# A change to a kernel

A Trainium2 kernel in raw Bass. Each change is traced through the code before it is run; then its result is given, and at the end why.

## The inputs

From the reference program:

~~~python
kernel_name = 'mk_pixart_seq_d2_seqx_r2_0ed7fa'
~~~

The reference program's inputs, by name, type and shape:

~~~text
x: float32 [8, 224, 512]
cond_1024: float32 [8, 512]
ctx_1024: float32 [8, 750, 512]
L0_xcond_ln1_w: float32 [1024, 512]
L0_xcond_ln1_b: float32 [1024]
L0_xcond_ln2_w: float32 [1024, 512]
L0_xcond_ln2_b: float32 [1024]
L0_xcond_ln3_w: float32 [1024, 512]
L0_xcond_ln3_b: float32 [1024]
L0_xcond_qkv_w: float32 [1536, 512]
L0_xcond_sa_out_w: float32 [512, 512]
L0_xcond_q_w: float32 [512, 512]
L0_xcond_k_w: float32 [512, 512]
L0_xcond_v_w: float32 [512, 512]
L0_xcond_ca_out_w: float32 [512, 512]
L0_xcond_ffn_w1: float32 [2048, 512]
L0_xcond_ffn_b1: float32 [2048]
L0_xcond_ffn_w2: float32 [512, 2048]
L0_xcond_ffn_b2: float32 [512]
L1_xcond_W_mod: float32 [512, 3072]
L1_xcond_b_mod: float32 [3072]
L1_xcond_W_qkv: float32 [512, 1536]
L1_xcond_b_qkv: float32 [1536]
L1_xcond_W_proj: float32 [512, 512]
L1_xcond_b_proj: float32 [512]
L1_xcond_W_qc: float32 [512, 512]
L1_xcond_b_qc: float32 [512]
L1_xcond_W_kvc: float32 [512, 1024]
L1_xcond_b_kvc: float32 [1024]
L1_xcond_W_cproj: float32 [512, 512]
L1_xcond_b_cproj: float32 [512]
L1_xcond_W_mlp1: float32 [512, 2048]
L1_xcond_b_mlp1: float32 [2048]
L1_xcond_W_mlp2: float32 [2048, 512]
L1_xcond_b_mlp2: float32 [512]
~~~

## The kernel

This version passes the check below. Parts that the changes do not touch are left out, as marked.

~~~python
from contextlib import ExitStack
import numpy as np
import concourse.bass as bass
from concourse import mybir
F32 = mybir.dt.float32
F32R = mybir.dt.float32r
BF16 = mybir.dt.bfloat16
ALU = mybir.AluOpType
ACT = mybir.ActivationFunctionType
AX = mybir.AxisListType
B, N, D = 8, 224, 512
NC = 750
H, HD = 16, 32
FF = 2048
P = 128
KT = D // P
TT, TP = 2, 112
HG = P // HD
NG = H // HG
SCALE = HD ** -0.5
STACK = 3 * HD
STACKM = STACK + 2
CHUNK = 1024
SWAP = [(i + HD // 2) % HD for i in range(HD)]
CREDIT = 16
class Tally:
    def __init__(self, sem):
        self.sem, self.base, self.per = sem, CREDIT, 0
    def at(self, rnd, n):
        return rnd * self.per + (self.base + n)
class Signals:
    def __init__(self, nc, ctx):
        def new(name):
            self.all[name] = Tally(ctx.enter_context(nc.semaphore(name)))
            return self.all[name]
# ... lines 36 to 53 left out
        self.stack_in0 = new("stack_in0")
        self.stack_in1 = new("stack_in1")
        self.x_out = new("x_out")
        self.two_waits = new("two_waits")
        self.stats = new("stats")
        self.ln_var = new("ln_var")
# ... lines 60 to 66 left out
        self.wk_free = new("wk_free")
# ... lines 68 to 73 left out
        self.f_flat = new("f_flat")
        self.f_hi = new("f_hi")
        self.f_lo = new("f_lo")
        self.max_full = new("max_full")
        self.max_free = new("max_free")
        self.m_top = new("m_top")
        self.m_ready = new("m_ready")
        self.shift_full = new("shift_full")
        self.shift_free = new("shift_free")
        self.s_full = new("s_full")
        self.s_free = new("s_free")
        self.av_done = new("av_done")
        self.e_sum = new("e_sum")
        self.sum_done = new("sum_done")
# ... lines 88 to 100 left out
    def plan(self, **per):
        for tally in self.all.values():
            tally.per = 0
        for name, n in per.items():
            self.all[name].per = n
    def close(self, once, rounds):
        for name, tally in self.all.items():
            tally.base += tally.per * (1 if name in once else rounds)
            tally.per = 0
ONCE = ("w_raw0", "w_raw1", "w_hi", "w_lo", "c_in", "const")
def f32(ap):
    return ap.bitcast(F32)
def three_passes(pe, out, w_hi, w_lo, x_hi, x_lo, first, last):
    pe.matmul(out, w_hi, x_hi, start=first, stop=False)
    pe.matmul(out, w_hi, x_lo, start=False, stop=False)
    return pe.matmul(out, w_lo, x_hi, start=False, stop=last)
def weight_chunks(w, hi, lo):
    rows, cols = w.shape
    wv = w.rearrange("(k p) n -> p k n", p=P)
    step = next(c for c in (CHUNK, 768, 512) if cols % c == 0)
    return [(wv[:, k, c:c + step], hi[:, k, c:c + step], lo[:, k, c:c + step])
            for k in range(rows // P) for c in range(0, cols, step)]
def weights_sync(sp, s, chunks, stage):
    for i, (raw, _, _) in enumerate(chunks):
        if i >= 2:
            sp.wait_ge(s.w_lo.sem, s.w_lo.at(0, i - 1))
        sp.dma_start(stage[:, i % 2, 0:raw.shape[1]], raw).then_inc((s.w_raw0, s.w_raw1)[i % 2].sem, 16)
def weights_scalar(act, s, chunks, stage):
    for i, (raw, hi, _) in enumerate(chunks):
        act.wait_ge((s.w_raw0, s.w_raw1)[i % 2].sem, (s.w_raw0, s.w_raw1)[i % 2].at(0, 16 * (i // 2 + 1)))
        act.activation(hi, stage[:, i % 2, 0:raw.shape[1]], ACT.Copy).then_inc(s.w_hi.sem, 1)
def weights_vector(dve, s, chunks, stage):
    for i, (raw, hi, lo) in enumerate(chunks):
        dve.wait_ge(s.w_hi.sem, s.w_hi.at(0, i + 1))
        dve.tensor_tensor(lo, stage[:, i % 2, 0:raw.shape[1]], f32(hi), ALU.subtract).then_inc(s.w_lo.sem, 1)
def weights_plan(chunks):
    n = len(chunks)
    return dict(w_raw0=16 * ((n + 1) // 2), w_raw1=16 * (n // 2), w_hi=n, w_lo=n)
def modulation(nc, s, t, io):
# ... lines 140 to 143 left out
    NV = len(chunks)
    with ExitStack() as ctx:
        def sb(name, shape, dt=F32):
            return ctx.enter_context(nc.sbuf_tensor(name, shape, dt))
# ... lines 148 to 151 left out
        ps_rows = ctx.enter_context(nc.psum_tensor("ps_rows", [B, 2, D], F32))
        ps_vec = ctx.enter_context(nc.psum_tensor("ps_vec", [P, NV, KT, B], F32))
# ... lines 154 to 175 left out
        def _(act):
            act.wait_ge(s.c_in.sem, s.c_in.at(0, 96))
            act.activation(cond[:, 1], cond[:, 1], ACT.Silu).then_inc(s.c_silu.sem, 1)
# ... lines 179 to 197 left out
        def _(dve):
            dve.wait_ge(s.c_in.sem, s.c_in.at(0, 96))
            for i in range(NV):
                dve.wait_ge(s.tr_full.sem, s.tr_full.at(0, i + 1))
                dve.tensor_tensor(rows[:, i, :], ps_rows[:, i % 2, :], bias[:, i, :], ALU.add).then_inc(s.tr_free.sem, 1)
            dve.wait_ge(s.mod_rows.sem, s.mod_rows.at(0, 1))
            for ln, sc, sh in ((0, 0, 1), (1, 2, 3), (2, 4, 5), (3, 7, 6), (5, 10, 9)):
                dve.tensor_scalar(t.mod[:, ln, 0], ps_vec[:, sc], 1.0, None, ALU.add)
                dve.tensor_copy(t.mod[:, ln, 1], ps_vec[:, sh])
            dve.memset(t.mod[:, 4, 0], 1.0)
            dve.memset(t.mod[:, 4, 1], 0.0)
            dve.drain()
        @block.gpsimd
        def _(pool):
            constants(pool, s, t)
    s.close((), 1)
CONSTS = 8
# ... lines 215 to 227 left out
def ln_vector_stats(dve, s, rnd, x, st, mv, tiles, pad, stats, var):
    for i in range(tiles):
        dve.bn_stats(st[:, i, :], x[:, i, :]).then_inc(stats.sem, 1)
    dve.wait_ge(stats.sem, stats.at(rnd, tiles))
    dve.tensor_copy(pad[:, 0:1], pad[:, 1:2])
    for i in range(tiles):
        dve.bn_aggr(mv[:, i, :], st[:, i, :]).then_inc(var.sem, 1)
def ln_pool_rstd(pool, s, rnd, mv, rs, eps, nh, tiles, var, rstd):
    pool.wait_ge(var.sem, var.at(rnd, tiles))
    pool.wait_ge(rstd.sem, rstd.at(rnd, 0))
    pool.tensor_tensor(rs[:, 0, :], mv[:, :, 1], eps, ALU.add).then_inc(rstd.sem, 1)
    pool.wait_ge(rstd.sem, rstd.at(rnd, 1))
    pool.tensor_tensor(rs[:, 1, :], rs[:, 0, :], nh, ALU.pow).then_inc(rstd.sem, 1)
def ln_vector_apply(dve, s, rnd, x, mv, rs, tiles, rstd, ready):
    dve.wait_ge(rstd.sem, rstd.at(rnd, 2))
    for i in range(tiles):
        dve.tensor_scalar(x[:, i, :], x[:, i, :], mv[:, i, 0:1], rs[:, 1, i:i + 1],
                          ALU.subtract, ALU.mult).then_inc(ready.sem, 1)
class Attention:
    def __init__(self, cross, layer):
        self.cross, self.layer = cross, layer
# ... lines 249 to 251 left out
        self.pairs = self.tiles // 2
        self.kcols = [(0, 376), (376, 750)] if cross else [(0, N)]
        self.fu = len(self.kcols) + 1
        self.mu = HG * (2 if cross else 1)
        self.gs = 1 if cross else 2
        self.fills = NG // self.gs // 2
        self.rope = layer == 0
        order = [("ctx", i) for i in range(8 if cross else 0)] + [("x", i) for i in range(2)]
# ... lines 260 to 262 left out
        cut = self.gs * self.fu
        self.front = order + f[:cut] + v + f[cut:]
        self.work = list(self.front)
        self.steps = [self.step(g) for g in range(NG)]
        for st in self.steps:
            self.work += [w for w in st if w[0] == "f"]
        self.work += [("y", i) for i in range(TT)]
        self.index = {w: i for i, w in enumerate(self.work)}
        assert len(self.work) % 2 == 0
        self.fn = {w: i for i, w in enumerate(w for w in self.work if w[0] == "f")}
    def step(self, g):
        m = [("m", g + 1, u) for u in range(self.mu)] if g + 1 < NG else []
        f = [("f", g + 2, u) for u in range(self.fu)] if self.cross and g + 2 < NG else []
        out = []
        for c in range(self.pairs):
            for j in range(HG):
                out.append(("s", g, c, j))
                if m and (not self.cross or j != 3):
                    out.append(m.pop(0))
            if c >= 1:
                out.append(("a", g, c - 1))
                if f:
                    out.append(f.pop(0))
        out += m + f
        if g + 1 < NG:
            out.append(("t", g + 1, 0))
        out.append(("a", g, self.pairs - 1))
        if g + 1 < NG:
            out.append(("t", g + 1, 1))
        out.append(("o", g))
        return out
    def first(self):
        return [("m", 0, u) for u in range(self.mu)] + [("t", 0, 0), ("t", 0, 1)]
    def events(self):
        return self.front + self.first() + [e for st in self.steps for e in st] + [("y", i) for i in range(TT)]
def attention_phase(nc, s, t, io, cross, layer, x_src, x_dst):
# ... lines 299 to 302 left out
    with ExitStack() as ctx:
        def sb(name, shape, dt=F32):
            return ctx.enter_context(nc.sbuf_tensor(f"{pre}{layer}_{name}", shape, dt))
        def psum(name, shape):
            return ctx.enter_context(nc.psum_tensor(f"{pre}{layer}_ps_{name}", shape, F32))
        names = dict(k="wk", q="wq", v="wv", o="wo")
        W = {}
# ... lines 310 to 323 left out
        stt, mv, rs = sb("st", [P, 8, 6]), sb("mv", [P, 8, 2]), sb("rs", [P, 2, 8])
# ... lines 325 to 339 left out
        fa, fs = sb("fa", [P, 2, wid]), sb("fs", [P, 2, wid]) if a.rope else None
# ... lines 341 to 343 left out
        mx, mhl = sb("mx", [TP, HG, TT]), sb("mhl", [TP, HG, TT, 2], BF16)
        mhf = sb("mhf", [TP, HG, TT])
        pt = sb("pt", [a.kp, 2, HG, 2, N])
        es = sb("es", [a.kp, HG, N])
# ... lines 348 to 355 left out
        ps_max = psum("max", [P, 2, 512])
# ... lines 357 to 359 left out
        def kstack(g, j, rows, c0, c1):
            if cross:
                return kst[0:rows, g % 2, j, c0:c1]
            return st2[0:rows, g // 2, 0, j, g % 2, c0:c1]
        def qstack(g, j, rows, c0, c1):
            if cross:
                return qst[0:rows, g % 2, j, c0:c1]
            return st2[0:rows, g // 2, 1, j, g % 2, c0:c1]
        def e_count(cs):
            g, c = divmod(cs, a.pairs)
            per = 2 * a.pairs - 1
            return g * per + (2 * c - 1 if c > 0 else 0)
        def f_width(u):
            return a.kcols[u][1] - a.kcols[u][0] if u < len(a.kcols) else N
        def f_dst(g, u, half):
            isq = u == a.fu - 1
            if not cross:
                return src[:, g // 2, 2 * isq + half, g % 2, :]
            return qsrc[:, half, :] if isq else ksrc[:, half, a.kcols[u][0]:a.kcols[u][1]]
        slots = 2
        dmas = 24 if cross else 12
# ... lines 381 to 384 left out
        s.plan(**weights_plan(chunks), x_in=16, res_in=16, ctx_in=16 * cross, gate_in=16 * gated,
             stack_in0=16 * dmas * a.fills, stack_in1=16 * dmas * a.fills, x_out=16,
# ... lines 387 to 392 left out
             m_top=NG, m_ready=NG, e_sum=NG * (2 * a.pairs - 1),
# ... lines 394 to 399 left out
        def _(sp):
# ... lines 401 to 417 left out
            with sp.Fori(0, B) as b:
                sp.wait_ge(s.wk_full.sem, s.wk_full.at(b, a.index[("x", 1)] + 1 - len(a.work)))
                sp.dma_start(xa[:], xv[b]).then_inc(s.x_in.sem, 16)
                if cross:
                    sp.wait_ge(s.wk_full.sem, s.wk_full.at(b, a.index[("ctx", 7)] + 1 - len(a.work)))
                    sp.dma_start(craw[:], io["ctx"][b].rearrange("(t p) d -> p t d", p=125)).then_inc(s.ctx_in.sem, 16)
                if gated:
                    sp.wait_ge(s.y_gate.sem, s.y_gate.at(b, 0))
                    sp.dma_start(gate[:], io["gates"][0, b].partition_broadcast(TP)).then_inc(s.gate_in.sem, 16)
                sp.wait_ge(s.x_out.sem, s.x_out.at(b, 0))
                sp.dma_start(res[:], xv[b]).then_inc(s.res_in.sem, 16)
                order = [0, 1, 2, 3] if cross else [0, 1]
                for i in order:
                    last_f = a.fn[("f", i if cross else 2 * i + 1, a.fu - 1)]
                    groups_done = i - 1 if cross else 2 * i - 2
                    sp.wait_ge(s.f_lo.sem, s.f_lo.at(b, last_f + 1))
                    sp.sem_inc(s.two_waits.sem, 1)
                    sp.wait_ge(s.s_full.sem, s.s_full.at(b, groups_done * HG * a.pairs))
                    sem = (s.stack_in0, s.stack_in1)[i % 2].sem
                    for j in range(HG):
                        r = slice(HD * j, HD * (j + 1))
                        if cross:
                            for row, kh, qh in ((0, 0, 0), (1, 0, 1), (2, 1, 0)):
                                to = slice(HD * row, HD * (row + 1))
                                sp.dma_start(f32(kst[to, i % 2, j, :]), f32(ksrc[r, kh, :])).then_inc(sem, 16)
                                sp.dma_start(f32(qst[to, i % 2, j, :]), f32(qsrc[r, qh, :])).then_inc(sem, 16)
                        else:
                            for row, kind in ((0, slice(0, 4, 2)), (1, slice(0, 4, 3)), (2, slice(1, 3, 1))):
                                to = slice(HD * row, HD * (row + 1))
                                sp.dma_start(f32(st2[to, i, :, j].rearrange("p a g n -> p a (g n)")),
                                             f32(src[r, i, kind].rearrange("p a g n -> p a (g n)"))).then_inc(sem, 16)
                sp.wait_ge(s.wk_free.sem, s.wk_free.at(b, len(a.work)))
                sp.dma_start(yv[b], res[:]).then_inc(s.x_out.sem, 16)
            sp.wait_ge(s.x_out.sem, s.x_out.at(B, 0))
        @block.tensor
        def _(pe):
            pe.wait_ge(s.w_lo.sem, s.w_lo.at(0, nchunks))
            pe.wait_ge(s.const.sem, s.const.at(0, 2))
            def batch(b):
                def bank(w):
                    i = a.index[w]
                    pe.wait_ge(s.wk_free.sem, s.wk_free.at(b, i - 1))
                    return wk[:, i % 2, :]
                def scores(g, c, j):
                    i = (g * a.pairs + c) * HG + j
                    if c == 0 and j in (0, 2):
                        pe.wait_ge(s.shift_free.sem, s.shift_free.at(b, 2 * g + j // 2 + 1))
                    pe.wait_ge(s.s_free.sem, s.s_free.at(b, i - 1))
                    for k in range(2):
                        kt = 2 * c + k
                        mm = pe.matmul(ps_s[0:a.kp, i % 2, k * N:(k + 1) * N],
                                       kstack(g, j, STACKM, kt * a.kp, (kt + 1) * a.kp),
                                       qstack(g, j, STACKM, 0, N), start=True, stop=True)
                    mm.then_inc(s.s_full.sem, 1)
                def values(g, c):
                    i = g * a.pairs + c
                    if c == 0:
                        pe.wait_ge(s.a_flat.sem, s.a_flat.at(b, g))
                    pe.wait_ge(s.s_free.sem, s.s_free.at(b, (i + 1) * HG))
                    for k in range(2):
                        for j in range(HG):
                            kt = 2 * c + k
                            h = g * HG + j
                            mm = pe.matmul(ps_o[HD * j:HD * (j + 1), 0:N], vt[:, kt, HD * h:HD * (h + 1)],
                                           pt[:, i % 2, j, k, :], start=(kt == 0), stop=(kt == a.tiles - 1))
                    mm.then_inc(s.av_done.sem, 1)
                def sums(g):
                    pe.wait_ge(s.e_sum.sem, s.e_sum.at(b, (g + 1) * (2 * a.pairs - 1)))
                    for j in range(HG):
                        mm = pe.matmul(ps_o[HD * j:HD * (j + 1), N:2 * N], t.ones[0:a.kp, 0:HD], es[:, j, :],
                                       start=True, stop=True)
                    mm.then_inc(s.sum_done.sem, 1)
                def maxima(g, u):
                    i = g * a.mu + u
                    if u == 0:
                        fill = (g // 2 if cross else 0) + 1
                        pe.wait_ge((s.stack_in0, s.stack_in1)[g % 2 if cross else g // 2].sem, (s.stack_in0, s.stack_in1)[g % 2 if cross else g // 2].at(b, 16 * dmas * fill))
                    if cross:
                        j, q = u // 2, u % 2
                        pe.wait_ge(s.max_free.sem, s.max_free.at(b, i))
                        for n, c0 in enumerate((0, NC - 376)):
                            mm = pe.matmul(ps_max[0:TP, n, 0:376], qstack(g, j, STACK, q * TP, (q + 1) * TP),
                                           kstack(g, j, STACK, c0, c0 + 376), start=True, stop=True)
                    else:
                        pe.wait_ge(s.max_free.sem, s.max_free.at(b, i - 1))
                        for q in range(TT):
                            mm = pe.matmul(ps_max[0:TP, i % 2, q * N:(q + 1) * N],
                                           qstack(g, u, STACK, q * TP, (q + 1) * TP),
                                           kstack(g, u, STACK, 0, N), start=True, stop=True)
                    mm.then_inc(s.max_full.sem, 1)
                def shifts(g, half):
                    if half == 0:
                        pe.wait_ge(s.m_ready.sem, s.m_ready.at(b, g + 1))
                    pe.wait_ge(s.shift_free.sem, s.shift_free.at(b, 2 * g + half))
                    for j in (2 * half, 2 * half + 1):
                        for q in range(TT):
                            c0 = (j % 2) * N + q * TP
                            mm = pe.matmul(ps_shift[STACK:STACKM, c0:c0 + TP], mhl[:, j, q, :],
                                           t.ident_bf[0:TP, 0:TP], start=True, stop=True)
                    mm.then_inc(s.shift_full.sem, 1)
                for e in a.events():
                    kind = e[0]
# ... lines 520 to 545 left out
                            pe.wait_ge(s.wk_free.sem, s.wk_free.at(b, a.index[("ctx", 7)] + 1))
# ... lines 547 to 557 left out
                        pe.wait_ge(s.wk_free.sem, s.wk_free.at(b, a.index[("ctx", 7)] + 1)) if cross else pe.wait_ge(s.xm_lo.sem, s.xm_lo.at(b, KT))
# ... lines 559 to 590 left out
        def _(dve):
# ... lines 592 to 596 left out
            def batch(b):
# ... lines 598 to 604 left out
                for e in a.events():
# ... lines 606 to 615 left out
                    elif kind == "x":
                        for kk in range(2):
                            k = 2 * e[1] + kk
                            dve.wait_ge(s.xm_lo.sem, s.xm_lo.at(b, k - 1))
                            dve.tensor_scalar(xm[:, k % 2, :], fr[:, kk * N:(kk + 1) * N],
                                                   t.mod[:, ln, 0, k, bass.ds(b, 1)], t.mod[:, ln, 1, k, bass.ds(b, 1)],
                                                   ALU.mult, ALU.add).then_inc((s.xm_ready, s.wk_free)[kk].sem, 1)
                    elif kind == "f":
                        _, g, u = e
                        n = a.fn[e]
                        isq = u == a.fu - 1
                        w = f_width(u)
                        c0 = 0 if isq else a.kcols[u][0]
                        dve.wait_ge(s.f_lo.sem, s.f_lo.at(b, n - 1))
                        if a.rope:
                            dve.tensor_tensor(fa[:, n % 2, 0:w], fr[:, 0:w], cos[:, c0:c0 + w], ALU.mult).then_inc(s.f_cos.sem, 1)
                            dve.stream_shuffle(fs[:, n % 2, 0:w], fr[:, 0:w], SWAP).then_inc(s.wk_free.sem, 1)
                        else:
                            bias = (bq if isq else bk)[:, g:g + 1]
                            dve.tensor_scalar(fa[:, n % 2, 0:w], fr[:, 0:w], bias, None, ALU.add).then_inc(s.wk_free.sem, 1)
                    elif kind == "v":
# ... lines 637 to 641 left out
                        else:
                            op = dve.tensor_copy(vt[:, i, :], fr[0:a.kp, :])
                        op.then_inc(s.wk_free.sem, 1)
                    elif kind == "m":
                        _, g, u = e
                        i = g * a.mu + u
                        dve.wait_ge(s.max_full.sem, s.max_full.at(b, i + 1))
                        if u == 0:
                            dve.wait_ge(s.m_ready.sem, s.m_ready.at(b, g))
                        if cross:
                            dve.tensor_reduce(mx[:, u // 2, u % 2:u % 2 + 1], ps_max[0:TP, :, 0:376], AX.XY,
                                              ALU.max).then_inc(s.max_free.sem, 1)
                        else:
                            dve.tensor_reduce(mx[:, u, :], ps_max[0:TP, i % 2, 0:2 * N].rearrange("p (a n) -> p a n", a=2),
                                              AX.X, ALU.max).then_inc(s.max_free.sem, 1)
                        if u == a.mu - 1:
                            dve.wait_ge(s.max_free.sem, s.max_free.at(b, i + 1))
                            dve.wait_ge(s.shift_full.sem, s.shift_full.at(b, 2 * g))
                            dve.tensor_copy(mhl[:, :, :, 0], mx[:]).then_inc(s.m_top.sem, 1)
                            dve.wait_ge(s.m_top.sem, s.m_top.at(b, g + 1))
                            dve.tensor_tensor(mhl[:, :, :, 1], mx[:], mhl[:, :, :, 0], ALU.subtract).then_inc(s.m_ready.sem, 1)
                    elif kind == "o":
                        g = e[1]
                        dve.wait_ge(s.sum_done.sem, s.sum_done.at(b, g + 1))
                        dve.wait_ge(s.a_lo.sem, s.a_lo.at(b, g))
                        dve.reciprocal(rec[:], ps_o[:, N:2 * N]).then_inc(s.a_rec.sem, 1)
# ... lines 668 to 688 left out
        def _(act):
            weights_scalar(act, s, chunks, stage)
            def batch(b):
                for e in a.events():
# ... lines 693 to 701 left out
                    elif kind == "x":
                        for kk in range(2):
# ... lines 704 to 706 left out
                            else:
                                act.wait_ge(s.wk_free.sem, s.wk_free.at(b, a.index[e] + 1))
                            act.activation(xh[:, k, :], xm[:, k % 2, :], ACT.Copy).then_inc(s.xm_hi.sem, 1)
                    elif kind == "f":
                        _, g, u = e
                        n = a.fn[e]
                        if u == 0:
                            if cross:
                                prev = g - 1 if g else 3
                                act.wait_ge((s.stack_in0, s.stack_in1)[prev % 2].sem, (s.stack_in0, s.stack_in1)[prev % 2].at(b, 16 * dmas * (prev // 2 + 1) - (0 if g else 16 * dmas * a.fills)))
                            elif g % 2 == 0:
                                act.wait_ge((s.stack_in0, s.stack_in1)[g // 2].sem, (s.stack_in0, s.stack_in1)[g // 2].at(b, 0))
                        act.wait_ge(s.f_flat.sem, s.f_flat.at(b, n + 1)) if a.rope else act.wait_ge(s.wk_free.sem, s.wk_free.at(b, a.index[e] + 1))
                        act.activation(f_dst(g, u, 0), fa[:, n % 2, 0:f_width(u)], ACT.Copy).then_inc(s.f_hi.sem, 1)
                    elif kind == "t":
                        _, g, half = e
                        act.wait_ge(s.shift_full.sem, s.shift_full.at(b, 2 * g + half + 1))
                        q = qst[STACK:STACKM, g % 2, 2 * half:2 * half + 2, :] if cross else \
                            st2[STACK:STACKM, g // 2, 1, 2 * half:2 * half + 2, g % 2, :]
                        act.activation(q, ps_shift[STACK:STACKM, 0:2 * N].rearrange("p (a n) -> p a n", a=2),
                                       ACT.Copy).then_inc(s.shift_free.sem, 1)
                    elif kind == "s":
                        _, g, c, j = e
                        cs = g * a.pairs + c
                        i = cs * HG + j
                        act.wait_ge(s.s_full.sem, s.s_full.at(b, i + 1))
                        if j == 0:
                            act.wait_ge(s.av_done.sem, s.av_done.at(b, cs - 1))
                            act.wait_ge(s.e_sum.sem, s.e_sum.at(b, e_count(cs - 1)))
                        act.activation(pt[:, cs % 2, j, :, :],
                                       ps_s[0:a.kp, i % 2, 0:2 * N].rearrange("p (a n) -> p a n", a=2),
                                       ACT.Exp, scale=SCALE).then_inc(s.s_free.sem, 1)
                    elif kind == "o":
                        g = e[1]
# ... lines 741 to 745 left out
        def _(pool):
            def batch(b):
# ... lines 748 to 751 left out
                for e in a.events():
                    kind = e[0]
                    if kind == "x":
                        for kk in range(2):
                            k = 2 * e[1] + kk
                            pool.wait_ge(s.xm_hi.sem, s.xm_hi.at(b, k + 1))
                            pool.tensor_tensor(xl[:, k, :], xm[:, k % 2, :], f32(xh[:, k, :]), ALU.subtract).then_inc(s.xm_lo.sem, 1)
                    elif kind == "f":
                        _, g, u = e
                        n = a.fn[e]
# ... lines 762 to 764 left out
                        if a.rope:
                            pool.wait_ge(s.wk_free.sem, s.wk_free.at(b, a.index[e] + 1))
                            pool.tensor_tensor(fs[:, n % 2, 0:w], fs[:, n % 2, 0:w], sin[:, c0:c0 + w], ALU.mult).then_inc(s.f_sin.sem, 1)
                            pool.wait_ge(s.f_sin.sem, s.f_sin.at(b, n + 1))
                            pool.tensor_tensor(fa[:, n % 2, 0:w], fa[:, n % 2, 0:w], fs[:, n % 2, 0:w], ALU.add).then_inc(s.f_flat.sem, 1)
                        pool.wait_ge(s.f_hi.sem, s.f_hi.at(b, n + 1))
                        pool.tensor_tensor(f_dst(g, u, 1), fa[:, n % 2, 0:w], f32(f_dst(g, u, 0)), ALU.subtract).then_inc(s.f_lo.sem, 1)
                    elif kind == "a":
                        _, g, c = e
                        cs = g * a.pairs + c
                        pool.wait_ge(s.s_free.sem, s.s_free.at(b, (cs + 1) * HG))
                        tile = [pt[:, cs % 2, :, k, :] for k in range(2)]
                        n = g * (2 * a.pairs - 1) + (2 * c - 1 if c else 0)
                        if c == 0:
                            pool.wait_ge(s.sum_done.sem, s.sum_done.at(b, g))
                            pool.tensor_tensor(es[:], tile[0], tile[1], ALU.add).then_inc(s.e_sum.sem, 1)
                        else:
                            for k in range(2):
                                pool.wait_ge(s.e_sum.sem, s.e_sum.at(b, n + k))
                                pool.tensor_tensor(es[:], es[:], tile[k], ALU.add).then_inc(s.e_sum.sem, 1)
                    elif kind == "o":
                        g = e[1]
                        pool.wait_ge(s.a_hi.sem, s.a_hi.at(b, g + 1))
                        pool.tensor_tensor(al[:, g, :], af[:], f32(ah[:, g, :]), ALU.subtract).then_inc(s.a_lo.sem, 1)
            with pool.Fori(0, B) as b:
                batch(b)
    s.close(ONCE, B)
def feed_forward(nc, s, t, io, layer, x_src, x_dst):
    ln = 3 * layer + 2
    PB = 2
    T4 = PB * TT
    M = PB * N
    FC = FF // P
    gated = layer == 1
    LAG = 2
    HS = 3
    with ExitStack() as ctx:
        def sb(name, shape, dt=F32):
            return ctx.enter_context(nc.sbuf_tensor(f"f{layer}_{name}", shape, dt))
# ... lines 804 to 808 left out
        stt, mv, rs = sb("st", [TP, T4, 6]), sb("mv", [TP, T4, 2]), sb("rs", [TP, 2, T4])
# ... lines 810 to 817 left out
        ps_u = ctx.enter_context(nc.psum_tensor(f"f{layer}_u", [P, 3, 512], F32))
        ps_t = ctx.enter_context(nc.psum_tensor(f"f{layer}_t", [P, 512], F32))
        ps_y = ctx.enter_context(nc.psum_tensor(f"f{layer}_y", [P, T4, 512], F32))
        R = B // PB
# ... lines 822 to 855 left out
                def up(f):
                    pe.wait_ge(s.g_flat.sem, s.g_flat.at(r, f - 2))
                    for k in range(KT):
                        c = slice(f * P, (f + 1) * P)
                        mm = three_passes(pe, ps_u[:, f % 3, 0:M], w1[0][:, k, c], w1[1][:, k, c],
                                          xh[:, k, :], xl[:, k, :], k == 0, k == KT - 1)
                    mm.then_inc(s.up_full.sem, 1)
                def down(f):
                    pe.wait_ge(s.g_lo.sem, s.g_lo.at(r, f + 1))
                    if f == 0:
                        pe.wait_ge(s.y_ready.sem, s.y_ready.at(r, 0))
                    for i in range(T4):
                        c = slice(i * TP, (i + 1) * TP)
                        mm = three_passes(pe, ps_y[0:TP, i, :], hh[:, f % HS, c], hl[:, f % HS, c],
                                          w2[0][:, f, :], w2[1][:, f, :], f == 0, f == FC - 1)
                        if f == FC - 1:
                            mm.then_inc(s.y_full.sem, 1)
                    if f < FC - 1:
                        mm.then_inc(s.down_done.sem, 1)
# ... lines 875 to 929 left out
        def _(pool):
            with pool.Fori(0, R) as r:
                ln_pool_rstd(pool, s, r, mv, rs, t.eps[0:TP, layer, 0:T4], t.neghalf[0:TP, 0:T4], T4, s.ln_var, s.rstd)
                for k in range(KT):
                    pool.wait_ge(s.xm_hi.sem, s.xm_hi.at(r, k + 1))
                    pool.tensor_tensor(xl[:, k, :], xm[:, k % 2, :], f32(xh[:, k, :]), ALU.subtract).then_inc(s.xm_lo.sem, 1)
    s.close(ONCE, R)
class Tables:
    def __init__(self, nc, ctx):
        def sb(name, shape, dt=F32):
            return ctx.enter_context(nc.sbuf_tensor(name, shape, dt))
        self.ident = sb("ident", [P, P])
        self.ident_bf = sb("ident_bf", [P, P], BF16)
        self.ones = sb("ones", [P, HD])
        self.neghalf = sb("neghalf", [P, 8])
        self.eps = sb("eps", [P, 2, 8])
        self.pad = sb("pad", [P, 2])
        self.mod = sb("mod", [P, 6, 2, KT, B])
# ... lines 948 to 953 left out
            def _(sp):
                for x in s.all.values():
                    sp.sem_inc(x.sem, CREDIT)
# ... lines 957 to 963 left out
def rope_tables():
    half = HD // 2
    inv = (np.float32(1.0) / np.float32(10000.0) ** (np.arange(half, dtype=np.float32) / np.float32(half))).astype(np.float32)
    ang = (np.arange(NC, dtype=np.float32)[:, None] * inv[None, :]).astype(np.float32)
    c, s = np.cos(ang).T.astype(np.float32), np.sin(ang).T.astype(np.float32)
    return np.tile(np.concatenate([c, c]), (HG, 1)), np.tile(np.concatenate([-s, s]), (HG, 1))
def kernel(**inputs):
# ... lines 971 to 993 left out
    io = {k: nc.dram_tensor(k, v.shape, F32, kind="ExternalInput").ap() for k, v in arrays.items()}
    io["out"] = nc.dram_tensor("out", (B, N, D), F32, kind="ExternalOutput").ap()
    for k in ("x1", "x2", "x3"):
        io[k] = nc.dram_tensor(k, (B, N, D), F32, kind="Internal").ap()
    io["gates"] = nc.dram_tensor("gates", (2, B, D), F32, kind="Internal").ap()
# ... lines 999 to 1002 left out
~~~

## The check

Each version is built for the chip and then run in the instruction-level simulator with its race detector on. The run must end, and the outputs must be finite and agree with the reference within bounds. A version can fail by a data race, a semaphore race, a deadlock, NaN or inf, wrong values, a read of memory that it has not written, or a refusal by the build. The simulator fills memory that was never written with NaN and refuses most reads of bytes that still belong to an earlier tile.

## Change 1, to the kernel above

~~~diff
--- before.py
+++ after.py
@@ -51,8 +51,10 @@
         self.res_in = new("res_in")
         self.ctx_in = new("ctx_in")
         self.gate_in = new("gate_in")
-        self.stack_in0 = new("stack_in0")
-        self.stack_in1 = new("stack_in1")
+        self.k_in0 = new("k_in0")
+        self.k_in1 = new("k_in1")
+        self.q_in0 = new("q_in0")
+        self.q_in1 = new("q_in1")
         self.x_out = new("x_out")
         self.two_waits = new("two_waits")
         self.stats = new("stats")
@@ -76,6 +78,7 @@
         self.f_lo = new("f_lo")
         self.max_full = new("max_full")
         self.max_free = new("max_free")
+        self.m_rows = new("m_rows")
         self.m_top = new("m_top")
         self.m_ready = new("m_ready")
         self.shift_full = new("shift_full")
@@ -252,7 +255,7 @@
         self.pairs = self.tiles // 2
         self.kcols = [(0, 376), (376, 750)] if cross else [(0, N)]
         self.fu = len(self.kcols) + 1
-        self.mu = HG * (2 if cross else 1)
+        self.mu = HG * (4 if cross else 1)
         self.gs = 1 if cross else 2
         self.fills = NG // self.gs // 2
         self.rope = layer == 0
@@ -261,40 +264,46 @@
         f = [("f", g, u) for g in groups for u in range(self.fu)]
         v = [("v", i) for i in range(self.tiles)]
         cut = self.gs * self.fu
-        self.front = order + f[:cut] + v + f[cut:]
-        self.work = list(self.front)
+        def fh(fs):
+            out = list(fs[:1])
+            for w, after in zip(fs, fs[1:] + [None]):
+                out += ([after] if after else []) + [("h", *w[1:])]
+            return out
+        if cross:
+            m = [("m", 0, u) for u in range(self.mu)]
+            self.front = order + fh(f[:3]) + v[:3]
+            for i in range(3):
+                self.front += fh([f[3 + i]]) + [v[3 + i]]
+            self.front += m[:8] + [("t", 0, 0)] + m[8:]
+        else:
+            self.front = order + fh(f[:cut]) + v + fh(f[cut:]) + [("m", 0, u) for u in range(self.mu)] + [("t", 0, 0)]
         self.steps = [self.step(g) for g in range(NG)]
-        for st in self.steps:
-            self.work += [w for w in st if w[0] == "f"]
-        self.work += [("y", i) for i in range(TT)]
+        self.body = self.front + [e for st in self.steps for e in st] + [("y", i) for i in range(TT)]
+        self.work = [e for e in self.body if e[0] in ("ctx", "x", "f", "v", "y")]
         self.index = {w: i for i, w in enumerate(self.work)}
         assert len(self.work) % 2 == 0
-        self.fn = {w: i for i, w in enumerate(w for w in self.work if w[0] == "f")}
+        self.fn = {w[1:]: i for i, w in enumerate(w for w in self.work if w[0] == "f")}
     def step(self, g):
-        m = [("m", g + 1, u) for u in range(self.mu)] if g + 1 < NG else []
-        f = [("f", g + 2, u) for u in range(self.fu)] if self.cross and g + 2 < NG else []
-        out = []
-        for c in range(self.pairs):
-            for j in range(HG):
-                out.append(("s", g, c, j))
-                if m and (not self.cross or j != 3):
-                    out.append(m.pop(0))
-            if c >= 1:
-                out.append(("a", g, c - 1))
-                if f:
-                    out.append(f.pop(0))
-        out += m + f
-        if g + 1 < NG:
-            out.append(("t", g + 1, 0))
-        out.append(("a", g, self.pairs - 1))
-        if g + 1 < NG:
-            out.append(("t", g + 1, 1))
-        out.append(("o", g))
-        return out
-    def first(self):
-        return [("m", 0, u) for u in range(self.mu)] + [("t", 0, 0), ("t", 0, 1)]
+        more = g + 1 < NG
+        m = [("m", g + 1, u) for u in range(self.mu)] if more else []
+        s = [[("s", g, c, j) for j in range(HG)] for c in range(self.pairs)]
+        e = [("e", g, c) for c in range(self.pairs)]
+        v = [("a", g, c) for c in range(self.pairs)]
+        o = [("o", g), ("d", g)]
+        if not self.cross:
+            out = s[0][:2] + [("t", g, 1)] + m[:1] + s[0][2:3] + m[1:2] + s[0][3:] + m[2:3] + e + m[3:] + v
+            return out + ([("t", g + 1, 0)] if more else []) + o
+        deep = g + 2 < NG
+        f = [("f", g + 2, u) for u in range(3)] if deep else [None] * 3
+        h = [("h", g + 2, u) for u in range(3)] if deep else [None] * 3
+        out = s[0][:2] + [("t", g, 1)] + s[0][2:] + [f[0]] + s[1] + [e[0], v[0], f[1]] + s[2] + [e[1], v[1]]
+        out += m[:2] + [h[0]] + m[2:4] + [e[2], v[2], h[1], f[2]] + m[4:7] + [o[0]] + m[7:8]
+        if more:
+            out += [("t", g + 1, 0)]
+        out += m[8:10] + [o[1], h[2]] + m[10:]
+        return [x for x in out if x]
     def events(self):
-        return self.front + self.first() + [e for st in self.steps for e in st] + [("y", i) for i in range(TT)]
+        return self.body
 def attention_phase(nc, s, t, io, cross, layer, x_src, x_dst):
     a = Attention(cross, layer)
     ln = 3 * layer + int(cross)
@@ -342,7 +351,7 @@
             cos, sin = sb("cos", [P, a.keys]), sb("sin", [P, a.keys])
         vt = sb("vt", [a.kp, a.tiles, D])
         mx, mhl = sb("mx", [TP, HG, TT]), sb("mhl", [TP, HG, TT, 2], BF16)
-        mhf = sb("mhf", [TP, HG, TT])
+        mx2 = sb("mx2", [TP, HG, TT, 2]) if cross else None
         pt = sb("pt", [a.kp, 2, HG, 2, N])
         es = sb("es", [a.kp, HG, N])
         rec, af = sb("rec", [P, N]), sb("af", [P, N])
@@ -369,6 +378,17 @@
             g, c = divmod(cs, a.pairs)
             per = 2 * a.pairs - 1
             return g * per + (2 * c - 1 if c > 0 else 0)
+        def sum_pair(eng, b, g, c):
+            cs = g * a.pairs + c
+            eng.wait_ge(s.s_free.sem, s.s_free.at(b, (cs + 1) * HG))
+            tile = [pt[:, cs % 2, :, k, :] for k in range(2)]
+            if c == 0:
+                eng.wait_ge(s.sum_done.sem, s.sum_done.at(b, g))
+                eng.tensor_tensor(es[:], tile[0], tile[1], ALU.add).then_inc(s.e_sum.sem, 1)
+            else:
+                for k in range(2):
+                    eng.wait_ge(s.e_sum.sem, s.e_sum.at(b, e_count(cs) + k))
+                    eng.tensor_tensor(es[:], es[:], tile[k], ALU.add).then_inc(s.e_sum.sem, 1)
         def f_width(u):
             return a.kcols[u][1] - a.kcols[u][0] if u < len(a.kcols) else N
         def f_dst(g, u, half):
@@ -377,20 +397,20 @@
                 return src[:, g // 2, 2 * isq + half, g % 2, :]
             return qsrc[:, half, :] if isq else ksrc[:, half, a.kcols[u][0]:a.kcols[u][1]]
         slots = 2
-        dmas = 24 if cross else 12
+        dmas = 12
         nchunks = len(chunks)
         nf = NG * a.fu
         gated = biased and not cross
         cn = biased and cross
         s.plan(**weights_plan(chunks), x_in=16, res_in=16, ctx_in=16 * cross, gate_in=16 * gated,
-             stack_in0=16 * dmas * a.fills, stack_in1=16 * dmas * a.fills, x_out=16,
+             k_in0=16 * dmas * a.fills, k_in1=16 * dmas * a.fills, q_in0=16 * dmas * a.fills * cross, q_in1=16 * dmas * a.fills * cross, x_out=16,
              wk_full=len(a.work), wk_free=len(a.work), max_full=NG * a.mu, max_free=NG * a.mu,
              s_full=NG * HG * a.pairs, s_free=NG * HG * a.pairs, shift_full=NG * 2, shift_free=NG * 2,
              av_done=NG * a.pairs, sum_done=NG, stats=TT, ln_var=TT, rstd=2, xn_ready=TT,
              cstats=6 * cn, cvar=6 * cn, crstd=2 * cn, cn_ready=6 * cn,
              xm_ready=KT // 2, xm_hi=KT, xm_lo=KT, cx_hi=8 * cross,
              f_cos=nf * a.rope, f_sin=nf * a.rope, f_flat=nf * a.rope, f_hi=nf, f_lo=nf,
-             m_top=NG, m_ready=NG, e_sum=NG * (2 * a.pairs - 1),
+             m_top=2 * NG, m_ready=2 * NG, m_rows=2 * NG * cross, e_sum=NG * (2 * a.pairs - 1),
              a_rec=NG, a_flat=NG, a_hi=NG, a_lo=NG, y_mid=TT * biased, y_gate=TT * gated,
              c_in=16 * 6, const=2)
         block = ctx.enter_context(nc.Block())
@@ -428,20 +448,31 @@
                 sp.dma_start(res[:], xv[b]).then_inc(s.res_in.sem, 16)
                 order = [0, 1, 2, 3] if cross else [0, 1]
                 for i in order:
-                    last_f = a.fn[("f", i if cross else 2 * i + 1, a.fu - 1)]
-                    groups_done = i - 1 if cross else 2 * i - 2
-                    sp.wait_ge(s.f_lo.sem, s.f_lo.at(b, last_f + 1))
-                    sp.sem_inc(s.two_waits.sem, 1)
-                    sp.wait_ge(s.s_full.sem, s.s_full.at(b, groups_done * HG * a.pairs))
-                    sem = (s.stack_in0, s.stack_in1)[i % 2].sem
-                    for j in range(HG):
-                        r = slice(HD * j, HD * (j + 1))
-                        if cross:
-                            for row, kh, qh in ((0, 0, 0), (1, 0, 1), (2, 1, 0)):
+                    if cross:
+                        done = s.s_full.at(b, (i - 1) * HG * a.pairs)
+                        sp.wait_ge(s.f_lo.sem, s.f_lo.at(b, a.fn[(i, 1)] + 1))
+                        sp.sem_inc(s.two_waits.sem, 1)
+                        sp.wait_ge(s.s_full.sem, done)
+                        sem = (s.k_in0, s.k_in1)[i % 2].sem
+                        for j in range(HG):
+                            r = slice(HD * j, HD * (j + 1))
+                            for row, kh in ((0, 0), (1, 0), (2, 1)):
                                 to = slice(HD * row, HD * (row + 1))
                                 sp.dma_start(f32(kst[to, i % 2, j, :]), f32(ksrc[r, kh, :])).then_inc(sem, 16)
+                        sp.wait_ge(s.f_lo.sem, s.f_lo.at(b, a.fn[(i, 2)] + 1))
+                        sem = (s.q_in0, s.q_in1)[i % 2].sem
+                        for j in range(HG):
+                            r = slice(HD * j, HD * (j + 1))
+                            for row, qh in ((0, 0), (1, 1), (2, 0)):
+                                to = slice(HD * row, HD * (row + 1))
                                 sp.dma_start(f32(qst[to, i % 2, j, :]), f32(qsrc[r, qh, :])).then_inc(sem, 16)
-                        else:
+                    else:
+                        sp.wait_ge(s.f_lo.sem, s.f_lo.at(b, a.fn[(2 * i + 1, 1)] + 1))
+                        sp.sem_inc(s.two_waits.sem, 1)
+                        sp.wait_ge(s.s_full.sem, s.s_full.at(b, (2 * i - 2) * HG * a.pairs))
+                        sem = (s.k_in0, s.k_in1)[i].sem
+                        for j in range(HG):
+                            r = slice(HD * j, HD * (j + 1))
                             for row, kind in ((0, slice(0, 4, 2)), (1, slice(0, 4, 3)), (2, slice(1, 3, 1))):
                                 to = slice(HD * row, HD * (row + 1))
                                 sp.dma_start(f32(st2[to, i, :, j].rearrange("p a g n -> p a (g n)")),
@@ -489,25 +520,24 @@
                     mm.then_inc(s.sum_done.sem, 1)
                 def maxima(g, u):
                     i = g * a.mu + u
+                    slot, fill = (g % 2, g // 2 + 1) if cross else (g // 2, 1)
                     if u == 0:
-                        fill = (g // 2 if cross else 0) + 1
-                        pe.wait_ge((s.stack_in0, s.stack_in1)[g % 2 if cross else g // 2].sem, (s.stack_in0, s.stack_in1)[g % 2 if cross else g // 2].at(b, 16 * dmas * fill))
+                        pe.wait_ge((s.k_in0, s.k_in1)[slot].sem, (s.k_in0, s.k_in1)[slot].at(b, 16 * dmas * fill))
+                        if cross:
+                            pe.wait_ge((s.q_in0, s.q_in1)[slot].sem, (s.q_in0, s.q_in1)[slot].at(b, 16 * dmas * fill))
+                    pe.wait_ge(s.max_free.sem, s.max_free.at(b, i - 1))
                     if cross:
-                        j, q = u // 2, u % 2
-                        pe.wait_ge(s.max_free.sem, s.max_free.at(b, i))
-                        for n, c0 in enumerate((0, NC - 376)):
-                            mm = pe.matmul(ps_max[0:TP, n, 0:376], qstack(g, j, STACK, q * TP, (q + 1) * TP),
-                                           kstack(g, j, STACK, c0, c0 + 376), start=True, stop=True)
+                        j, q, c0 = u // 4, u // 2 % 2, (0, NC - 376)[u % 2]
+                        mm = pe.matmul(ps_max[0:TP, i % 2, 0:376], qstack(g, j, STACK, q * TP, (q + 1) * TP),
+                                       kstack(g, j, STACK, c0, c0 + 376), start=True, stop=True)
                     else:
-                        pe.wait_ge(s.max_free.sem, s.max_free.at(b, i - 1))
                         for q in range(TT):
                             mm = pe.matmul(ps_max[0:TP, i % 2, q * N:(q + 1) * N],
                                            qstack(g, u, STACK, q * TP, (q + 1) * TP),
                                            kstack(g, u, STACK, 0, N), start=True, stop=True)
                     mm.then_inc(s.max_full.sem, 1)
                 def shifts(g, half):
-                    if half == 0:
-                        pe.wait_ge(s.m_ready.sem, s.m_ready.at(b, g + 1))
+                    pe.wait_ge(s.m_ready.sem, s.m_ready.at(b, 2 * g + half + 1))
                     pe.wait_ge(s.shift_free.sem, s.shift_free.at(b, 2 * g + half))
                     for j in (2 * half, 2 * half + 1):
                         for q in range(TT):
@@ -622,7 +652,7 @@
                                                    ALU.mult, ALU.add).then_inc((s.xm_ready, s.wk_free)[kk].sem, 1)
                     elif kind == "f":
                         _, g, u = e
-                        n = a.fn[e]
+                        n = a.fn[e[1:]]
                         isq = u == a.fu - 1
                         w = f_width(u)
                         c0 = 0 if isq else a.kcols[u][0]
@@ -646,20 +676,26 @@
                         _, g, u = e
                         i = g * a.mu + u
                         dve.wait_ge(s.max_full.sem, s.max_full.at(b, i + 1))
-                        if u == 0:
-                            dve.wait_ge(s.m_ready.sem, s.m_ready.at(b, g))
+                        half, nth = 2 * u // a.mu, 2 * g + 2 * u // a.mu
+                        last = (u + 1) % (a.mu // 2) == 0
                         if cross:
-                            dve.tensor_reduce(mx[:, u // 2, u % 2:u % 2 + 1], ps_max[0:TP, :, 0:376], AX.XY,
+                            dve.tensor_reduce(mx2[:, u // 4, u // 2 % 2, u % 2:u % 2 + 1], ps_max[0:TP, i % 2, 0:376], AX.X,
                                               ALU.max).then_inc(s.max_free.sem, 1)
                         else:
                             dve.tensor_reduce(mx[:, u, :], ps_max[0:TP, i % 2, 0:2 * N].rearrange("p (a n) -> p a n", a=2),
                                               AX.X, ALU.max).then_inc(s.max_free.sem, 1)
-                        if u == a.mu - 1:
+                        if last:
+                            hs = slice(2 * half, 2 * half + 2)
                             dve.wait_ge(s.max_free.sem, s.max_free.at(b, i + 1))
-                            dve.wait_ge(s.shift_full.sem, s.shift_full.at(b, 2 * g))
-                            dve.tensor_copy(mhl[:, :, :, 0], mx[:]).then_inc(s.m_top.sem, 1)
-                            dve.wait_ge(s.m_top.sem, s.m_top.at(b, g + 1))
-                            dve.tensor_tensor(mhl[:, :, :, 1], mx[:], mhl[:, :, :, 0], ALU.subtract).then_inc(s.m_ready.sem, 1)
+                            if cross:
+                                dve.tensor_tensor(mx[:, hs, :], mx2[:, hs, :, 0], mx2[:, hs, :, 1], ALU.max).then_inc(s.m_rows.sem, 1)
+                                dve.wait_ge(s.m_rows.sem, s.m_rows.at(b, nth + 1))
+                            dve.wait_ge(s.shift_full.sem, s.shift_full.at(b, nth - 1))
+                            dve.tensor_copy(mhl[:, hs, :, 0], mx[:, hs, :]).then_inc(s.m_top.sem, 1)
+                            dve.wait_ge(s.m_top.sem, s.m_top.at(b, nth + 1))
+                            dve.tensor_tensor(mhl[:, hs, :, 1], mx[:, hs, :], mhl[:, hs, :, 0], ALU.subtract).then_inc(s.m_ready.sem, 1)
+                    elif kind == "e" and e[2] in (0, a.pairs - 1):
+                        sum_pair(dve, b, e[1], e[2])
                     elif kind == "o":
                         g = e[1]
                         dve.wait_ge(s.sum_done.sem, s.sum_done.at(b, g + 1))
@@ -707,16 +743,17 @@
                             else:
                                 act.wait_ge(s.wk_free.sem, s.wk_free.at(b, a.index[e] + 1))
                             act.activation(xh[:, k, :], xm[:, k % 2, :], ACT.Copy).then_inc(s.xm_hi.sem, 1)
-                    elif kind == "f":
+                    elif kind == "h":
                         _, g, u = e
-                        n = a.fn[e]
-                        if u == 0:
-                            if cross:
+                        n = a.fn[e[1:]]
+                        if cross:
+                            if u != 1:
                                 prev = g - 1 if g else 3
-                                act.wait_ge((s.stack_in0, s.stack_in1)[prev % 2].sem, (s.stack_in0, s.stack_in1)[prev % 2].at(b, 16 * dmas * (prev // 2 + 1) - (0 if g else 16 * dmas * a.fills)))
-                            elif g % 2 == 0:
-                                act.wait_ge((s.stack_in0, s.stack_in1)[g // 2].sem, (s.stack_in0, s.stack_in1)[g // 2].at(b, 0))
-                        act.wait_ge(s.f_flat.sem, s.f_flat.at(b, n + 1)) if a.rope else act.wait_ge(s.wk_free.sem, s.wk_free.at(b, a.index[e] + 1))
+                                filled = ((s.k_in0, s.k_in1), None, (s.q_in0, s.q_in1))[u][prev % 2]
+                                act.wait_ge(filled.sem, filled.at(b, 16 * dmas * (prev // 2 + 1) - (0 if g else 16 * dmas * a.fills)))
+                        elif g % 2 == 0 and u == 0:
+                            act.wait_ge((s.k_in0, s.k_in1)[g // 2].sem, (s.k_in0, s.k_in1)[g // 2].at(b, 0))
+                        act.wait_ge(s.f_flat.sem, s.f_flat.at(b, n + 1)) if a.rope else act.wait_ge(s.wk_free.sem, s.wk_free.at(b, a.index[("f", g, u)] + 1))
                         act.activation(f_dst(g, u, 0), fa[:, n % 2, 0:f_width(u)], ACT.Copy).then_inc(s.f_hi.sem, 1)
                     elif kind == "t":
                         _, g, half = e
@@ -736,7 +773,7 @@
                         act.activation(pt[:, cs % 2, j, :, :],
                                        ps_s[0:a.kp, i % 2, 0:2 * N].rearrange("p (a n) -> p a n", a=2),
                                        ACT.Exp, scale=SCALE).then_inc(s.s_free.sem, 1)
-                    elif kind == "o":
+                    elif kind == "d":
                         g = e[1]
                         act.wait_ge(s.a_flat.sem, s.a_flat.at(b, g + 1))
                         act.activation(ah[:, g, :], af[:], ACT.Copy).then_inc(s.a_hi.sem, 1)
@@ -758,7 +795,7 @@
                             pool.tensor_tensor(xl[:, k, :], xm[:, k % 2, :], f32(xh[:, k, :]), ALU.subtract).then_inc(s.xm_lo.sem, 1)
                     elif kind == "f":
                         _, g, u = e
-                        n = a.fn[e]
+                        n = a.fn[e[1:]]
                         isq = u == a.fu - 1
                         w = f_width(u)
                         c0 = 0 if isq else a.kcols[u][0]
@@ -767,22 +804,14 @@
                             pool.tensor_tensor(fs[:, n % 2, 0:w], fs[:, n % 2, 0:w], sin[:, c0:c0 + w], ALU.mult).then_inc(s.f_sin.sem, 1)
                             pool.wait_ge(s.f_sin.sem, s.f_sin.at(b, n + 1))
                             pool.tensor_tensor(fa[:, n % 2, 0:w], fa[:, n % 2, 0:w], fs[:, n % 2, 0:w], ALU.add).then_inc(s.f_flat.sem, 1)
+                    elif kind == "h":
+                        _, g, u = e
+                        n = a.fn[e[1:]]
                         pool.wait_ge(s.f_hi.sem, s.f_hi.at(b, n + 1))
-                        pool.tensor_tensor(f_dst(g, u, 1), fa[:, n % 2, 0:w], f32(f_dst(g, u, 0)), ALU.subtract).then_inc(s.f_lo.sem, 1)
-                    elif kind == "a":
-                        _, g, c = e
-                        cs = g * a.pairs + c
-                        pool.wait_ge(s.s_free.sem, s.s_free.at(b, (cs + 1) * HG))
-                        tile = [pt[:, cs % 2, :, k, :] for k in range(2)]
-                        n = g * (2 * a.pairs - 1) + (2 * c - 1 if c else 0)
-                        if c == 0:
-                            pool.wait_ge(s.sum_done.sem, s.sum_done.at(b, g))
-                            pool.tensor_tensor(es[:], tile[0], tile[1], ALU.add).then_inc(s.e_sum.sem, 1)
-                        else:
-                            for k in range(2):
-                                pool.wait_ge(s.e_sum.sem, s.e_sum.at(b, n + k))
-                                pool.tensor_tensor(es[:], es[:], tile[k], ALU.add).then_inc(s.e_sum.sem, 1)
-                    elif kind == "o":
+                        pool.tensor_tensor(f_dst(g, u, 1), fa[:, n % 2, 0:f_width(u)], f32(f_dst(g, u, 0)), ALU.subtract).then_inc(s.f_lo.sem, 1)
+                    elif kind == "e" and e[2] not in (0, a.pairs - 1):
+                        sum_pair(pool, b, e[1], e[2])
+                    elif kind == "d":
                         g = e[1]
                         pool.wait_ge(s.a_hi.sem, s.a_hi.at(b, g + 1))
                         pool.tensor_tensor(al[:, g, :], af[:], f32(ah[:, g, :]), ALU.subtract).then_inc(s.a_lo.sem, 1)
~~~

### Trace

1. Hunks in order.
- `stack_in0/1` become `k_in0/1` and `q_in0/1`; `m_rows` is new.
- `Attention`: cross `mu` 8 to 16. New events `h` (hi/lo split), `e` (row sum) and `d` (output split). `work` is derived from `body`, and `fn` is keyed by `(g, u)`.
- `mhf` goes and `mx2` comes (64 B per partition, cross only). `sum_pair` is shared by Vector and Pool.
- `dmas` is 12; `m_top` and `m_ready` become 2·NG.
- SP: K and Q fills wait separately.
- PE: cross maxima use one bank each, and shifts wait per half.
- DVE: per-half maxima, no `m_ready` wait at u == 0, and `e` events.
- ACT: `f` becomes `h`, `o` becomes `d`. Pool: `f` is split into `f` and `h`; `a` becomes the middle `e`; `o` becomes `d`.

2. Are the sequences complete? `fh(f[:3])` gives f0 f1 h0 f2 h1 h2, each once. Noncross `fh` of four gives f0 f1 h0 f2 h1 f3 h2 h3. The cross step emits m[:2], 2:4, 4:7, 7:8, 8:10 and 10:, all sixteen once. With kp 125 and 750 keys there are six tiles and pairs = 3; work is 8+2+12+6+2 = 30, even. `None` entries are filtered.

3. Fill counts. Cross K: 4 heads × 3 rows = 12 DMAs, and Q the same; two fills per slot per batch give 384, matching `16 * dmas * a.fills`. Noncross: 12 DMAs, one fill, 192 on `k_in`, and `q_in` has per = 0.

4. Can a later fill meet a `k_in0` wait at 192? Fill 2 follows `f_lo` of (2,1), so ACT has passed h(1,0), the waiter on `k_in0` 192, and it follows `s_full` 12, so PE has passed maxima(0). For `q_in0`, fill 2 follows `f_lo` of (2,2), hence h(1,2). In the next batch, fill 0 waits `s_full` at −12, which means group 2 is scored. The increments and waits are ordered.

5. Are sources overwritten under a DMA? h(G,0) waits for K fill G−1 before writing `ksrc`; h(G,1) follows it on ACT; h(G,2) waits for Q fill G−1. At G = 0 the wait is `at(b, 0)`, the prior batch's fills. SP's K fill waits `a.fn[(i, 1)] + 1`, so both key column ranges have hi and lo; Q waits for (i,2). Destination slot i%2 is protected by `done`, scores through i−2. The Q fill comes after that same wait.

6. `fa` reuse. DVE f number n waits `f_lo` n−1, so Pool's h of n−2 is done. Does it cycle? In cross step g, f0 needs h(g+1,1), f1 needs h(g+1,2) from the previous step's tail, and f2 needs h0, which precedes it on ACT and Pool. h0 needs the DVE copy of f0, earlier, and K fill g+1, whose inputs come from step g−1 or the front. No cycle. With rope, Pool runs f(n+1) before h(n), but on the other slot, and h waits `f_hi`, which follows `f_flat`.

7. Two engines increment `e_sum`. Group g cross: DVE c = 0 waits `sum_done` g and raises the count to 5g+1. Pool c = 1 waits 5g+1 and 5g+2 and raises it to 5g+3. DVE c = 2 waits 5g+3 and 5g+4 and raises it to 5g+5. PE sums wait 5(g+1). The next c = 0 needs `sum_done` g+1. Increments form a single chain, so no wait can be met by another engine's out-of-turn increment. Noncross has pairs 1, so every sum is on DVE.

8. Is `pt` overwritten early? Exp of cs waits `e_count(cs-1)`, which counts every sum through cs−2, the slot's last user, and `av_done` cs−1 covers PE's read. For cs = 3g+2 it needs 5g+1, the DVE e0, which sits before f1 and waits only on c = 0 exps. For cs = 3g+3 it needs 5g+3, Pool's e1, which precedes Pool's h0. Both are reachable.

9. Cross maxima. PE waits `max_free` i−1, so reduce i−2 on bank i%2 is complete, and DVE reads the other bank meanwhile. The Trainium skill's PSUM page makes collisions a matter of bank × quadrant; these are different banks. Columns 0–375 and 374–749 cover 750. `mx2[:, u//4, u//2%2, u%2]` fills 4×2×2, u = 0..7 filling heads 0 and 1.

10. Half boundaries. Cross u = 7 and 15 are `last`, with half 0 and 1; noncross u = 1 and 3. `max_free` i+1 precedes the read of `mx2` or `mx`; `m_rows` nth+1 precedes the copy; `m_top` nth+1 precedes the subtraction. Totals are 8 per batch each.

11. The removed `m_ready` wait at u == 0 guarded `mx` against overwrite while the old subtraction reads it. Is it replaced? PE issues t(g,1), which waits `m_ready` 2g+2, before any maxima(g+1) in both step layouts. DVE's reduce waits `max_full` from that maximum, so the subtraction is complete. `mx2` is protected by the `m_rows` wait on DVE.

12. `mhl` and `ps_shift`. The copy of half nth waits `shift_full` nth−1, so shift nth−2, the last reader of that half, is done. PE waits `m_ready` 2g+half+1 before reading and `shift_free` 2g+half before rewriting the bank. Scores at j = 2 wait `shift_free` 2g+2; t(g,1) precedes them on PE and on ACT after two exps. ACT overwrites rows 96–97 of a slot after `shift_full`, later on PE than the older scores; the tensor engine page says matmuls complete in program order.

13. Output tail. DVE o(g) waits `sum_done` g+1 and `a_lo` g, Pool's d(g−1). In cross, PE runs m4–m6, then sums, whose `e_sum` 5g+5 comes from DVE e2, earlier. ACT runs t(g+1,0) before d(g); that needs m7's `m_ready`, after DVE o(g), which does not need d(g). `values(g+1)` waits `a_flat`, so `ps_o` is not overwritten; sums' start bits come after the values accumulation is finished.

14. Last cross step g = 3: no m, f or h; t(3,1) finds `m_ready` 8 from step 2. Offsets −12, −8 and −2 stay within `CREDIT` 16. Operands all start at partition 0; the new reduce has one PSUM input. Space grows 32 B.

15. The PE event dispatch and DVE's `wk_full` test are left out (520–545, 606–615), so how they treat the new kinds is unseen.

16. Weighing: every printed dependency closes. The riskiest new access is the reduce into `mx` without its own wait, closed by `m_ready` at `2 * g + half + 1` in `shifts` ahead of the next maxima. Next is the shared `e_sum`, closed by its serial chain. The forecast is a pass.

Verdict before the run: it passes the check (chance of passing: 84 in 100).

### Result

The version passed the check.

## Why change 1 passed

A near version deadlocked:

~~~text
DeadlockException: Deadlock detected!
simulate(): machine quiescent with 33 timeline(s) still parked — deadlock:
  core 0 I-1126: parked on SemWait { wait: SyncWait { sync_type: semaphore, id: 141, ant_name: Some("f_lo"), wait_mode: sem_ge_reg, wait_value: None, wait_reg: Some("DVE_tmp_1123") }, receive_overhead_ns: 7 }
  core 0 I-1399: parked on SemWait { wait: SyncWait { sync_type: semaphore, id: 139, ant_name: Some("f_flat"), wait_mode: sem_ge_reg, wait_value: None, wait_reg: Some("Activation_tmp_1396") }, receive_overhead_ns: 8 }
[cut]
~~~

From that version to this one:

~~~diff
--- before.py
+++ after.py
@@ -265,13 +265,17 @@
         v = [("v", i) for i in range(self.tiles)]
         cut = self.gs * self.fu
-        h = [("h", *w[1:]) for w in f]
+        def fh(fs):
+            out = list(fs[:1])
+            for w, after in zip(fs, fs[1:] + [None]):
+                out += ([after] if after else []) + [("h", *w[1:])]
+            return out
         if cross:
             m = [("m", 0, u) for u in range(self.mu)]
-            self.front = order + f[:3] + h[:3] + v[:3]
+            self.front = order + fh(f[:3]) + v[:3]
             for i in range(3):
-                self.front += [f[3 + i], h[3 + i], v[3 + i]]
+                self.front += fh([f[3 + i]]) + [v[3 + i]]
             self.front += m[:8] + [("t", 0, 0)] + m[8:]
         else:
-            self.front = order + f[:cut] + h[:cut] + v + f[cut:] + h[cut:] + [("m", 0, u) for u in range(self.mu)] + [("t", 0, 0)]
+            self.front = order + fh(f[:cut]) + v + fh(f[cut:]) + [("m", 0, u) for u in range(self.mu)] + [("t", 0, 0)]
         self.steps = [self.step(g) for g in range(NG)]
         self.body = self.front + [e for st in self.steps for e in st] + [("y", i) for i in range(TT)]
~~~

The easiest place to break is the order of `f` and `h` in the front of a rope phase. The code decides it: DVE's `f` number n waits `s.f_lo.at(b, n - 1)`, so f2 (n = 2) needs one `f_lo`, which only Pool's h0 adds. Pool's own `f` under `a.rope` waits `s.wk_free.at(b, a.index[e] + 1)`, met by DVE's `stream_shuffle` for that same `f`. Pool must therefore run h0 before its f2.

`fh` gives f0 f1 h0 f2 h1 and so on: at most two `f` stand ahead of their `h`, matching the two `fa` slots. The cross steps also keep h0 and h1 ahead of f2.

The near version ran `f[:cut] + h[:cut]`, with cut 4 when not cross. Pool reached f2 before h0 and waited for DVE's f2, while DVE's f2 waited `f_lo` from h0. The message shows a DVE register wait on `f_lo` and an Activation wait on `f_flat`, likely DVE's f2 and ACT's h2, since f0 and f1 alone can supply two `f_flat`. The Pool wait is not in the shown part, and the phase is not named. Without rope, Pool has nothing to do at `f`, so this cycle needs rope.

On a chip. No chip run of this version is shown, and a pass in the simulator leaves that open.

The trace in hindsight. The forecast was right. Step 6 decided it: it ties `fa` reuse to `f_lo` and sees h0 precede f2 on Pool. It traces this only for the cross step; the front, where the near version stopped, is only listed in step 2.

Step 8 is false in "waits only on c = 0 exps": `sum_pair` at c == 0 also waits `s.sum_done.at(b, g)`. That count comes from the previous group, so the close stands.

Step 14 is false in "Space grows 32 B" for the non-cross phase: `mx2` (64 B) is cross only and `mhf` (32 B) goes everywhere, so non-cross shrinks by 32 B. Its "Operands all start at partition 0" holds only for the compute operands on the changed lines: `ps_shift[STACK:STACKM, c0:c0 + TP]` starts at partition 96.

Step 6's "from the previous step's tail" is false for step 0, where h(1,2) comes from the front; it still precedes f1, so the close stands.

Step 13's PE order rests on the left-out dispatch, which step 15 leaves open; the simulator pass settles that doubt for the simulator only.

To carry over. When one event is split in two on an in-order engine, list each engine's new order and check that no producer half stands behind a first half whose operands wait on it. With two buffer slots, the third first-half must come after the first second-half.
